# A change to a kernel

A Trainium2 kernel in raw Bass. Each change is traced through the code before it is run; then its result is given, and at the end why.

## The inputs

From the reference program:

~~~python
kernel_name = 'mk_seq_postln_d1_jaxref_r8_f4a712'
_drawn_inputs = setup_inputs
def setup_inputs(seed: int=0):
    np.random.seed(seed)
    _w = jnp.asarray
    def _L0_attn_setup():
        import jax, jax.numpy as jnp
        import numpy as np
        B, T, DM = (2, 256, 128)
        DH = 128
        NH = DM // DH
        ROTARY_BASE = 10000.0
        def fractional_rope(x, base):
            dh = x.shape[-1]
            rot, skip = jnp.split(x, 2, axis=-1)
            width = rot.shape[-1]
            half = width // 2
            t = rot.shape[-2]
            positions = jnp.arange(t)[:, None]
            dims = jnp.arange(half)
            ang_freqs = jnp.power(base, -dims / half)[None, :]
            radians = positions * ang_freqs
            cos = jnp.cos(radians).astype(x.dtype)
            sin = jnp.sin(radians).astype(x.dtype)
            even, odd = jnp.split(rot, 2, axis=-1)
            r_even = even * cos - odd * sin
            r_odd = even * sin + odd * cos
            return jnp.concatenate([r_even, r_odd, skip], axis=-1)
        key = jax.random.key(seed)
        ks = jax.random.split(key, 5)
        scale = (1.0 / DM) ** 0.5
        x = jax.random.normal(ks[0], (B, T, DM), dtype=jnp.float32)
        wq = jax.random.normal(ks[1], (NH, DM, DH), dtype=jnp.float32) * scale
        wk = jax.random.normal(ks[2], (NH, DM, DH), dtype=jnp.float32) * scale
        wv = jax.random.normal(ks[3], (NH, DM, DH), dtype=jnp.float32) * scale
        wo = jax.random.normal(ks[4], (NH * DH, DM), dtype=jnp.float32) * (1.0 / (NH * DH)) ** 0.5
        return {'x': x, 'wq': wq, 'wk': wk, 'wv': wv, 'wo': wo}
    _L0_attn_in = _L0_attn_setup()
    def _L0_ffn_setup():
        import jax, jax.numpy as jnp
        import numpy as np
        def _binarize(w):
            alpha = jax.lax.stop_gradient(jnp.mean(jnp.abs(w), axis=1, keepdims=True))
            bw = alpha * jnp.sign(w)
            return w + jax.lax.stop_gradient(bw - w)
        key = jax.random.key(seed)
        k1, k2, k3, k4, k5 = jax.random.split(key, 5)
        D, H = (128, 512)
        x = jax.random.normal(k1, (64, 196, D), dtype=jnp.float32)
        w1 = jax.random.normal(k2, (H, D), dtype=jnp.float32) * 0.02
        b1 = jax.random.normal(k3, (H,), dtype=jnp.float32) * 0.02
        w2 = jax.random.normal(k4, (D, H), dtype=jnp.float32) * 0.02
        b2 = jax.random.normal(k5, (D,), dtype=jnp.float32) * 0.02
        return {'x': x, 'w1': w1, 'b1': b1, 'w2': w2, 'b2': b2}
    _L0_ffn_in = _L0_ffn_setup()
    _d = {'L0_attn_x': _L0_attn_in['x'], 'L0_attn_wq': _L0_attn_in['wq'], 'L0_attn_wk': _L0_attn_in['wk'], 'L0_attn_wv': _L0_attn_in['wv'], 'L0_attn_wo': _L0_attn_in['wo'], 'L0_ffn_w1': _L0_ffn_in['w1'], 'L0_ffn_b1': _L0_ffn_in['b1'], 'L0_ffn_w2': _L0_ffn_in['w2'], 'L0_ffn_b2': _L0_ffn_in['b2']}
    _x0 = _d['L0_attn_x']
    _d['L0_attn_x'] = jax.random.normal(jax.random.fold_in(jax.random.key(seed), 1), (8, 1024, 128), dtype=_x0.dtype)
    del _x0
    return _d
def setup_inputs(seed=0):
    import zlib
    import numpy as np
    out = dict(_drawn_inputs(seed))
    spreads = {}
    factors = {'L0_attn_wq': 6.157, 'L0_attn_wk': 6.087, 'L0_ffn_b1': 8.0, 'L0_ffn_b2': 2.786}
    for name, (base, spread) in spreads.items():
        noise = np.random.default_rng([zlib.crc32(name.encode()), seed]).standard_normal(out[name].shape)
        drawn = base * np.exp(spread * noise) if base else spread * noise
        out[name] = jnp.asarray(drawn.astype(out[name].dtype))
    for name, factor in factors.items():
        out[name] = (out[name] * factor).astype(out[name].dtype)
    return out
~~~

## The kernel

This version passes the check below. Parts that the changes do not touch are left out, as marked.

~~~python
import numpy as np
import concourse.bass as bass
from concourse import mybir
from contextlib import ExitStack
F32 = mybir.dt.float32
F32R = mybir.dt.float32r
BF16 = mybir.dt.bfloat16
ALU = mybir.AluOpType
ACT = mybir.ActivationFunctionType
AX = mybir.AxisListType
LN_EPS = 1e-5
MASKED = -1e30
def attention_ffn_kernel(nc, x, wq, wk, wv, wo, w1, b1, w2, b2, cos_t, sin_t, out):
    B, T, D = x.shape
    H = w1.shape[0]
    P = 128
    NT = T // P
    NF = H // P
    BANK = 512
    TG = BANK // P
    NG = NT // TG
    ROT = D // 2
    HALF = ROT // 2
    ROW = [P * (r * (r + 1) // 2) for r in range(NT + 1)]
    KEYS = [TG * (g + 1) for g in range(NG)]
    NPT = sum(KEYS)
    ACT_PT = NPT - 4
    DVE_PT = NPT - ACT_PT
    LN_STEPS = 9
    FACTOR_STEPS = 7
    MEAN, VAR, RSTD = 2, 7, 8
    ctx = ExitStack()
    with ctx:
        def sb(name, shape, dt=F32):
            return ctx.enter_context(nc.sbuf_tensor(name, shape, dt))
        def sem(name):
            return ctx.enter_context(nc.semaphore(name))
# ... lines 38 to 40 left out
        minus_half = sb("minus_half", [P, NT])
# ... lines 42 to 82 left out
        res1 = sb("res1", [P, NT, D])
        stat1 = sb("stat1", [P, NT, 6])
        ln1 = sb("ln1", [P, LN_STEPS, NT])
# ... lines 86 to 92 left out
        res2 = sb("res2", [P, NT, D])
        stat2 = sb("stat2", [P, NT, 6])
        ln2 = sb("ln2", [P, LN_STEPS, NT])
        y_out = sb("y_out", [P, NT, D])
        wide = [ctx.enter_context(nc.psum_tensor(f"wide{i}", [P, 2 * BANK], F32)) for i in range(2)]
        turn = [ctx.enter_context(nc.psum_tensor(f"turn{i}", [P, BANK], F32)) for i in range(2)]
        acc = [ctx.enter_context(nc.psum_tensor(f"acc{i}", [P, BANK], F32)) for i in range(2)]
        s_wqk_in, s_table_in, s_w_in = sem("s_wqk_in"), sem("s_table_in"), sem("s_w_in")
        s_xq_in, s_xa_in, s_stored = sem("s_xq_in"), sem("s_xa_in"), sem("s_stored")
# ... lines 102 to 110 left out
        s_max, s_rinv, s_res1, s_stat1, s_x1 = sem("s_max"), sem("s_rinv"), sem("s_res1"), sem("s_stat1"), sem("s_x1")
        s_probT_dve, s_hid_lo_dve, s_factors = sem("s_probT_dve"), sem("s_hid_lo_dve"), sem("s_factors")
        s_stats_tail = sem("s_stats_tail")
        s_rstd = sem("s_rstd")
        s_x1T_lo, s_hid_hi, s_res2, s_stat2, s_y = sem("s_x1T_lo"), sem("s_hid_hi"), sem("s_res2"), sem("s_stat2"), sem("s_y")
        s_rot_add, s_hid_lo, s_ln1, s_ln2 = sem("s_rot_add"), sem("s_hid_lo"), sem("s_ln1"), sem("s_ln2")
        def at(per, c, k):
            return per * c[0] + (per * c[1] + k)
        def run_steps(eng, step):
            for b in range(-1, 4):
                step(b)
            with eng.Fori(4, B - 1) as b:
                step(b)
            step(B - 1)
        def halves(h):
            return slice(h * BANK, (h + 1) * BANK)
        def tiles(h):
            return range(TG * h, TG * (h + 1))
        x1_last = xq
        z5, z6, z7 = (B - 3, 0), (B - 2, 0), (B - 1, 0)
        def stages(b):
            if not isinstance(b, int):
                return True, True, True, True, True
            return b < B - 1, b >= 0, b >= 1, b >= 2, b >= 3
        block = ctx.enter_context(nc.Block())
        @block.sync
        def _(sp):
            sp.dma_start(xq[:, :, :], x[0].rearrange("(n p) d -> p n d", p=P)).then_inc(s_xq_in, 16)
            sp.dma_start(wqk[:, 0:D], wq[0]).then_inc(s_wqk_in, 16)
            sp.dma_start(wqk[:, D:2 * D], wk[0]).then_inc(s_wqk_in, 16)
            sp.dma_start(cos_sb[:, :, :, :], cos_t).then_inc(s_table_in, 16)
            sp.dma_start(sin_sb[:, :, :, :], sin_t).then_inc(s_table_in, 16)
            sp.dma_start(wv_sb[:, :], wv[0]).then_inc(s_w_in, 16)
            sp.dma_start(wo_sb[:, :], wo).then_inc(s_w_in, 16)
            sp.dma_start(w1_sb[:, :, :], w1.rearrange("(p f) d -> p f d", f=NF)).then_inc(s_w_in, 16)
            sp.dma_start(w2_sb[:, :], w2).then_inc(s_w_in, 16)
            sp.dma_start(b1_sb[:, :], b1.rearrange("(p f) -> p f", f=NF)).then_inc(s_w_in, 16)
            sp.dma_start(b2_sb[:, :], b2.rearrange("(p a) -> p a", a=1)).then_inc(s_w_in, 16)
            def step(b):
                has_q, has_a, _, _, has_z = stages(b)
                if has_q and has_a:
                    sp.wait_ge(s_xT, at(NG, (b, 0), NG))
                    sp.dma_start(xq[:, :, :], x[b + 1].rearrange("(n p) d -> p n d", p=P)).then_inc(s_xq_in, 16)
                if has_a:
                    if not (isinstance(b, int) and b == 0):
                        sp.wait_ge(s_res1, at(NT, (b, 0), 0))
                    sp.dma_start(xa[:, :, :], x[b].rearrange("(n p) d -> p n d", p=P)).then_inc(s_xa_in, 16)
                if has_z:
                    sp.wait_ge(s_y, at(1, (b, -3), 1))
                    sp.dma_start(out[b - 3].rearrange("(n p) d -> p n d", p=P), y_out[:, :, :]).then_inc(s_stored, 16)
            run_steps(sp, step)
            for c in (z5, z6):
                sp.wait_ge(s_y, at(1, c, 1))
                sp.dma_start(out[c[0]].rearrange("(n p) d -> p n d", p=P), y_out[:, :, :]).then_inc(s_stored, 16)
            for h in range(NG):
                sp.wait_ge(s_y, at(1, z7, h + 1))
                sp.dma_start(out[B - 1][halves(h), :].rearrange("(n p) d -> p n d", p=P),
                             y_out[:, TG * h:TG * (h + 1), :]).then_inc(s_stored, 16)
            sp.wait_ge(s_stored, 16 * (B - 1 + NG))
        @block.gpsimd
        def _(pool):
            pool.memset(ident[:, :], 0.0).then_inc(s_const, 1)
            pool.memset(ident_bf[:, :], 0.0).then_inc(s_const, 1)
            pool.memset(mask_bf[:, :], 0.0).then_inc(s_const, 1)
            for c, value in ((minus_half[:, :], -0.5), (halves_c[:, :, :], 0.5), (inv_d_c[:, :], 1.0 / D),
                             (eps_c[:, :], LN_EPS)):
                pool.memset(c, value).then_inc(s_const, 1)
            pool.wait_ge(s_const, 7)
            for m in (ident, ident_bf):
                pool.affine_select(out=m[:, :], in_=m[:, :], compare_op=ALU.not_equal, fill=1.0,
                                   base=0, pattern=[[-1, P]], channel_multiplier=1).then_inc(s_const, 1)
            pool.affine_select(out=mask_bf[:, :], in_=mask_bf[:, :], compare_op=ALU.is_ge, fill=MASKED,
                               base=0, pattern=[[-1, P]], channel_multiplier=1).then_inc(s_const, 1)
            def norm_factors(stat, ln, done, c):
                def after(n):
                    pool.wait_ge(done, at(LN_STEPS, c, n))
                mean_e, m2_e, mean_o, m2_o = (stat[:, :, j] for j in (1, 2, 4, 5))
                total, diff, mean, half, m2, part, half2, var, rstd = (ln[:, j, :] for j in range(LN_STEPS))
                pool.tensor_tensor(total, mean_e, mean_o, ALU.add).then_inc(done, 1)
                pool.tensor_tensor(diff, mean_e, mean_o, ALU.subtract).then_inc(done, 1)
                pool.tensor_tensor(m2, m2_e, m2_o, ALU.add).then_inc(done, 1)
                after(2)
                pool.tensor_tensor(ln[:, 2:4, :], ln[:, 0:2, :], halves_c[:, :, :], ALU.mult).then_inc(done, 1)
                after(3)
                pool.tensor_tensor(part, m2, inv_d_c[:, :], ALU.mult).then_inc(done, 1)
                after(4)
                pool.tensor_tensor(half2, half, half, ALU.mult).then_inc(done, 1)
                after(6)
                pool.tensor_tensor(var, part, half2, ALU.add).then_inc(done, 1)
                after(7)
                pool.tensor_tensor(var, var, eps_c[:, :], ALU.add).then_inc(done, 1)
                after(8)
                pool.tensor_tensor(rstd, var, minus_half[:, :], ALU.pow).then_inc(done, 1)
            def step(b):
                has_q, has_a, has_f, has_o, has_z = stages(b)
                q, f, z = (b, 1), (b, -1), (b, -3)
                if has_z:
                    pool.wait_ge(s_stat2, at(1, z, 1))
                    norm_factors(stat2, ln2, s_ln2, z)
                if has_f:
                    pool.wait_ge(s_stat1, at(1, f, 1))
                    norm_factors(stat1, ln1, s_ln1, f)
                if isinstance(b, int) and b == B - 1:
                    pool.wait_ge(s_stat2, at(1, z5, 1))
                    norm_factors(stat2, ln2, s_ln2, z5)
                if has_q:
                    for h in range(NG):
                        rows = slice(2 * TG * h, 2 * TG * (h + 1))
                        pool.wait_ge(s_rot_mul, at(NG, q, h + 1))
                        pool.tensor_tensor(qk_tok[:, rows, 0:ROT], rot_cos[:, rows, :], rot_sin[:, rows, :],
                                           ALU.add).then_inc(s_rot_add, 1)
                if has_f:
                    for j in range(0, NF, 2 if not has_q else 1):
                        pool.wait_ge(s_hid_hi, at(NF, f, j + 1))
                        pool.tensor_tensor(hid_lo[:, j, :], hid[:, j, :], hid_hi[:, j, :].bitcast(F32),
                                           ALU.subtract).then_inc(s_hid_lo, 1)
            run_steps(pool, step)
            def rstd(ln, h, n, k=1):
                pool.wait_ge(s_factors, FACTOR_STEPS * (n + 1))
                ts = slice(TG * h, TG * (h + k))
                pool.tensor_tensor(ln[:, RSTD, ts], ln[:, VAR, ts], minus_half[:, ts], ALU.pow).then_inc(s_rstd, 1)
            def hidden_low(h):
                for j in range(0, NF, 2):
                    pool.wait_ge(s_hid_hi, at(NF, z7, NF * h + j + 1))
                    pool.tensor_tensor(hid_lo[:, j, halves(h)], hid[:, j, halves(h)],
                                       hid_hi[:, j, halves(h)].bitcast(F32), ALU.subtract).then_inc(s_hid_lo, 1)
            rstd(ln1, 0, 0)
            rstd(ln1, 1, 1)
            hidden_low(0)
            hidden_low(1)
            rstd(ln2, 0, 2, NG)
            rstd(ln2, 0, 3)
            rstd(ln2, 1, 4)
        def slot_of_probT(g, j):
            return sum(KEYS[:g]) + j
        @block.tensor
        def _(pe):
            pe.wait_ge(s_const, 10)
            def setup_turn_wv():
                pe.wait_ge(s_w_in, 16 * 6)
                pe.transpose(acc[1][:, 0:P], wv_sb[:, :], ident[:, :]).then_inc(s_prep_pe, 1)
            def setup_turn_sgn1():
                pe.wait_ge(s_prep, 1)
                for f in range(NF):
                    ins = pe.transpose(acc[0][:, f * P:(f + 1) * P], sgn1[:, f, :], ident[:, :])
                ins.then_inc(s_prep_pe, 1)
            def setup_wvo():
                pe.wait_ge(s_prep, 2)
                pe.matmul(acc[1][:, P:P + D], wvT[:, :], wo_sb[:, :], start=True, stop=True).then_inc(s_prep_pe, 1)
            def setup_turn_sgn2():
                pe.wait_ge(s_prep, 4)
                blocks = sgn2[:, :].rearrange("d (p f) -> d f p", f=NF)
                for f in range(NF):
                    ins = pe.transpose(acc[1][:, f * P:(f + 1) * P], blocks[:, f, :], ident[:, :])
                ins.then_inc(s_prep_pe, 1)
            def step(b):
                has_q, has_a, has_f, has_o, has_z = stages(b)
                q, a, f, o, z = (b, 1), (b, 0), (b, -1), (b, -2), (b, -3)
                def scores(r):
# ... lines 270 to 288 left out
                    ins.then_inc(s_score, 1)
                def turn_x1(h):
                    pe.wait_ge(s_x1, at(NG, f, h + 1))
                    wait_probT_read(1, h)
                    for t in range(TG):
                        ins = pe.transpose(turn[h][:, t * P:(t + 1) * P], x1[:, TG * h + t, :], ident[:, :])
                    ins.then_inc(s_x1T, 1)
                def wait_probT_read(g, j):
                    u = slot_of_probT(g, j)
                    if u < ACT_PT:
                        pe.wait_ge(s_probT_act, at(ACT_PT, a, u + 1))
                    else:
                        pe.wait_ge(s_probT_dve, at(DVE_PT, a, u + 1 - ACT_PT))
                def turn_prob(g, j):
                    u = slot_of_probT(g, j)
                    pe.wait_ge(s_exp, at(NT, a, TG * (g + 1)))
                    if g == 1 and j in (0, 1) and has_o:
                        pe.wait_ge(s_res2, at(NG, o, j + 1))
                    elif g == 1 and j in (0, 1):
                        pe.wait_ge(s_xT_lo, at(NG, q, j + 1))
                    elif g == 1 and j in (2, 3) and has_f:
                        pe.wait_ge(s_x1T_lo, at(NG, f, j - 1))
                    elif u >= 2:
                        wait_probT_read(g if j >= 2 else g - 1, j - 2 if j >= 2 else KEYS[g - 1] - 2 + j)
# ... lines 313 to 317 left out
                def weigh(g, j, c):
# ... lines 319 to 325 left out
                    else:
                        pe.wait_ge(s_probT_dve, at(DVE_PT, c, u + 1 - ACT_PT))
                    lo = max(j - TG * g, 0) * P
                    ins = pe.matmul(acc[g][:, lo:BANK], xa[:, j, :], probT[g][:, j, lo:BANK],
# ... lines 330 to 332 left out
                def project_out(g, c):
                    pe.wait_ge(s_px_out, at(NG, c, g + 1))
                    for t in range(TG):
                        ins = pe.matmul(acc[g][:, t * D:(t + 1) * D], pxT[:, g, t * P:(t + 1) * P], wvo[:, :],
                                        start=True, stop=True)
                    ins.then_inc(s_proj, 1)
                def turn_x(h):
# ... lines 340 to 344 left out
                    ins.then_inc(s_xT, 1)
                def up(j):
                    if j == 0:
                        pe.wait_ge(s_x1T_hi, at(NG, f, NG))
                        pe.wait_ge(s_x1T_lo, at(NG, f, NG))
                    if j >= 2:
                        pe.wait_ge(s_gelu, at(NF, f, j - 1))
                    elif has_q:
                        pe.wait_ge(s_rot_mul, at(NG, q, j + 1))
                        pe.wait_ge(s_skip, at(NG, q, j + 1))
                    else:
                        pe.wait_ge(s_exp, at(NT, a, NT - 1 + j))
                    for h in range(NG):
                        cols = slice(h * BANK, (h + 1) * BANK)
                        pe.matmul(wide[j % 2][:, cols], sgn1T[:, j, :], x1T_hi[:, cols], start=True, stop=False)
                        ins = pe.matmul(wide[j % 2][:, cols], sgn1T[:, j, :], x1T_lo[:, cols], start=False, stop=True)
                    ins.then_inc(s_up, 1)
# ... lines 362 to 373 left out
                def down(h):
                    pe.wait_ge(s_res1, at(NT, f, TG * (h + 1)))
                    cols = slice(h * BANK, (h + 1) * BANK)
                    for j in range(NF):
                        pe.wait_ge(s_hid_hi, at(NF, o, j + 1))
                        pe.wait_ge(s_hid_lo, at(NF, o, j + 1))
                        pe.matmul(acc[h][:, :], sgn2T[:, j, :], hid_hi[:, j, cols], start=j == 0, stop=False)
                        ins = pe.matmul(acc[h][:, :], sgn2T[:, j, :], hid_lo[:, j, cols], start=False, stop=j == NF - 1)
                    ins.then_inc(s_down, 1)
                def turn_qk(n):
# ... lines 384 to 393 left out
                    ins.then_inc(s_qkT, 1)
                def turn_y(h):
                    pe.wait_ge(s_y_out, at(NG, o, h + 1))
                    if has_q:
                        pe.wait_ge(s_xT_lo, at(NG, q, h + 1))
                    else:
                        wait_probT_read(0, KEYS[0] - 2 + h)
                    for t in range(TG):
                        me = slice((TG * h + t) * P, (TG * h + t + 1) * P)
                        ins = pe.transpose(turn[h][:, t * P:(t + 1) * P], yT[:, me], ident[:, :])
                    ins.then_inc(s_yT, 1)
# ... lines 405 to 494 left out
            def weigh(j):
                pe.wait_ge(s_probT_dve if slot_of_probT(1, j) >= ACT_PT else s_probT_act,
                           at(DVE_PT, z7, slot_of_probT(1, j) + 1 - ACT_PT) if slot_of_probT(1, j) >= ACT_PT
                           else at(ACT_PT, z7, slot_of_probT(1, j) + 1))
# ... lines 499 to 503 left out
            def down(j, h, dst, pool_count, dve_count):
                if j % 2 == 0:
                    pe.wait_ge(s_hid_lo, pool_count)
                else:
                    pe.wait_ge(s_hid_lo_dve, dve_count)
                pe.matmul(dst, sgn2T[:, j, :], hid_hi[:, j, halves(h)], start=j == 0, stop=False)
                ins = pe.matmul(dst, sgn2T[:, j, :], hid_lo[:, j, halves(h)], start=False, stop=j == NF - 1)
                if j == NF - 1:
                    ins.then_inc(s_down, 1)
            def turn_y(h, c):
                pe.wait_ge(s_y_out, at(NG, c, h + 1))
                for t in range(TG):
                    me = slice((TG * h + t) * P, (TG * h + t + 1) * P)
                    ins = pe.transpose(turn[h][:, t * P:(t + 1) * P], yT[:, me], ident[:, :])
                ins.then_inc(s_yT, 1)
            def turn_x1(h):
                pe.wait_ge(s_x1, at(NG, z7, h + 1))
                for t in range(TG):
                    ins = pe.transpose(turn[h][:, t * P:(t + 1) * P], x1_last[:, TG * h + t, :], ident[:, :])
                ins.then_inc(s_x1T, 1)
            def up(h):
                pe.wait_ge(s_x1T_hi, at(NG, z7, h + 1))
                pe.wait_ge(s_x1T_lo, at(NG, z7, h + 1))
                for j in range(NF):
                    if h > 0:
                        pe.wait_ge(s_gelu, at(NF, z7, j + 1))
                    bank = wide[j % 2][:, halves(j // 2)]
                    pe.matmul(bank, sgn1T[:, j, :], x1T_hi[:, halves(h)], start=True, stop=False)
                    pe.matmul(bank, sgn1T[:, j, :], x1T_lo[:, halves(h)], start=False, stop=True).then_inc(s_up, 1)
            for j in range(KEYS[1]):
                weigh(j)
            pe.wait_ge(s_probT_dve, at(DVE_PT, z7, DVE_PT - 1))
            turn_x1(0)
            pe.wait_ge(s_px_out, at(NG, z7, 2))
            for t in range(TG):
                ins = pe.matmul(acc[1][:, t * D:(t + 1) * D], pxT[:, 1, t * P:(t + 1) * P], wvo[:, :],
                                start=True, stop=True)
            ins.then_inc(s_proj, 1)
            pe.wait_ge(s_gelu, at(NF, z6, 3))
            for j in range(NF):
                for h in range(NG):
                    down(j, h, wide[0][:, halves(h)], at(NF, z6, j // 2 + 1), j // 2 + 1)
            pe.wait_ge(s_y_out, at(NG, z6, NG))
            pe.wait_ge(s_gelu, at(NF, z6, NF))
            up(0)
            pe.wait_ge(s_x1T_lo, at(NG, z7, 1))
            turn_y(0, z6)
            pe.wait_ge(s_probT_dve, at(DVE_PT, z7, DVE_PT))
            turn_y(1, z6)
            pe.wait_ge(s_res2, at(NG, z6, 2))
            turn_x1(1)
            up(1)
            for h in range(NG):
                pe.wait_ge(s_res1, at(NT, z7, TG * (h + 1)))
                for j in range(NF):
                    n = 2 * (h + 1) + j // 2 + 1
                    down(j, h, acc[h][:, :], at(NF, z6, n), n)
            pe.wait_ge(s_res2, at(NG, z6, 1))
            turn_y(0, z7)
            pe.wait_ge(s_x1T_lo, at(NG, z7, NG))
            turn_y(1, z7)
        @block.scalar
        def _(act):
            def step(b):
                has_q, has_a, has_f, has_o, has_z = stages(b)
                q, a, f, o, z = (b, 1), (b, 0), (b, -1), (b, -2), (b, -3)
                def exponentials(r):
                    if r == 0 and not (isinstance(b, int) and b == 0):
                        act.wait_ge(s_rinv, at(1, a, 0))
                    act.wait_ge(s_max, at(NT, a, r + 1))
                    act.activation(prob[:, ROW[r]:ROW[r + 1]], wide[r % 2][:, 0:(r + 1) * P], ACT.Exp,
                                   bias=negmax[:, r:r + 1], accum_out=rowsum[:, r:r + 1]).then_inc(s_exp, 1)
                def probT_out(g, j):
                    act.wait_ge(s_probT, at(NPT, a, slot_of_probT(g, j) + 1))
                    lo = max(j - TG * g, 0) * P
                    act.activation(probT[g][:, j, lo:BANK], turn[j % 2][:, lo:BANK], ACT.Copy).then_inc(s_probT_act, 1)
                def high_part(dst, src, ready, per, c, k, done):
                    act.wait_ge(ready, at(per, c, k))
                    act.activation(dst, src, ACT.Copy).then_inc(done, 1)
                def gelu(j):
                    act.wait_ge(s_up, at(NF, f, j + 1))
                    act.activation(hid[:, j, :], wide[j % 2][:, :], ACT.Gelu, bias=b1_sb[:, j:j + 1],
                                   scale=alpha1[:, j:j + 1]).then_inc(s_gelu, 1)
                def px_out(g, c):
                    act.wait_ge(s_px, at(NG, c, g + 1))
                    act.activation(pxT[:, g, :], acc[g][:, :], ACT.Copy).then_inc(s_px_out, 1)
                def y_out_half(h):
                    act.wait_ge(s_down, at(NG, o, h + 1))
                    act.activation(yT[:, halves(h)], acc[h][:, :], ACT.Identity, bias=b2_sb[:, 0:1],
                                   scale=alpha2[:, 0:1]).then_inc(s_y_out, 1)
                def skipped(h):
                    act.wait_ge(s_rot_mul, at(NG, q, h + 1))
                    act.activation(qk_tok[:, 2 * TG * h:2 * TG * (h + 1), ROT:D],
                                   wide[h][:, :].rearrange("p (n d) -> p n d", d=D)[:, :, ROT:D],
                                   ACT.Copy).then_inc(s_skip, 1)
                def qkT_high(n):
                    high_part(qkT_hi[:, n % 2, halves(n // 2)], turn[n % 2][:, :], s_qkT, 2 * NG, q, n + 1, s_qkT_hi)
# ... lines 601 to 650 left out
                    qkT_high(3)
            run_steps(act, step)
            def y_out_half(h, src, c):
                act.wait_ge(s_down, at(NG, c, h + 1))
                act.activation(yT[:, halves(h)], src, ACT.Identity, bias=b2_sb[:, 0:1],
                               scale=alpha2[:, 0:1]).then_inc(s_y_out, 1)
            def x1T_high(h):
                act.wait_ge(s_x1T, at(NG, z7, h + 1))
                act.activation(x1T_hi[:, halves(h)], turn[h][:, :], ACT.Copy).then_inc(s_x1T_hi, 1)
            def gelu(h):
                for j in range(NF):
                    act.wait_ge(s_up, at(NF, z7, NF * h + j + 1))
                    act.activation(hid[:, j, halves(h)], wide[j % 2][:, halves(j // 2)], ACT.Gelu,
                                   bias=b1_sb[:, j:j + 1], scale=alpha1[:, j:j + 1]).then_inc(s_gelu, 1)
            act.wait_ge(s_px, at(NG, z7, 2))
            act.activation(pxT[:, 1, :], acc[1][:, :], ACT.Copy).then_inc(s_px_out, 1)
            x1T_high(0)
            for h in range(NG):
                y_out_half(h, wide[0][:, halves(h)], z6)
            gelu(0)
            x1T_high(1)
            gelu(1)
            for h in range(NG):
                y_out_half(h, acc[h][:, :], z7)
        @block.vector
        def _(dve):
            dve.wait_ge(s_wqk_in, 32)
            dve.tensor_scalar(wqk[:, 0:D], wqk[:, 0:D], 1.0 / D, None, ALU.mult).then_inc(s_prep_dve, 1)
            dve.wait_ge(s_prep_dve, 1)
            dve.tensor_copy(wqk_hi[:, :], wqk[:, :]).then_inc(s_prep_dve, 1)
            dve.wait_ge(s_prep_dve, 2)
            dve.tensor_tensor(wqk_lo[:, :], wqk[:, :], wqk_hi[:, :].bitcast(F32), ALU.subtract).then_inc(s_prep_dve, 1)
            def setup_signs1():
                dve.wait_ge(s_w_in, 16 * 6)
                dve.tensor_scalar(neg1[:, :, :], w1_sb[:, :, :], 0.0, None, ALU.is_lt).then_inc(s_prep_dve, 1)
                dve.tensor_scalar(neg2[:, :], w2_sb[:, :], 0.0, None, ALU.is_lt).then_inc(s_prep_dve, 1)
                dve.wait_ge(s_prep_dve, 5)
                dve.scalar_tensor_tensor(sgn1[:, :, :], w1_sb[:, :, :], 0.0, neg1[:, :, :], ALU.is_gt,
                                         ALU.subtract).then_inc(s_prep, 1)
            def setup_wvT():
                dve.wait_ge(s_prep_pe, 1)
                dve.tensor_copy(wvT[:, :], acc[1][:, 0:P]).then_inc(s_prep, 1)
            def setup_signs2():
                dve.scalar_tensor_tensor(sgn2[:, :], w2_sb[:, :], 0.0, neg2[:, :], ALU.is_gt,
                                         ALU.subtract).then_inc(s_prep, 1)
                dve.wait_ge(s_prep_pe, 2)
                dve.tensor_copy(sgn1T[:, :, :].rearrange("p f m -> p (f m)"), acc[0][:, :])
            def setup_wvo():
                dve.wait_ge(s_prep_pe, 3)
                dve.tensor_copy(wvo[:, :], acc[1][:, P:P + D]).then_inc(s_prep, 1)
            def setup_magnitudes():
                dve.tensor_reduce(sum1[:, :], w1_sb[:, :, :], axis=AX.X, op=ALU.add, apply_absolute_value=True).then_inc(s_prep_dve, 1)
                dve.tensor_reduce(sum2[:, :], w2_sb[:, :], axis=AX.X, op=ALU.add, apply_absolute_value=True).then_inc(s_prep_dve, 1)
            def setup_last():
                dve.wait_ge(s_prep_dve, 7)
                dve.tensor_scalar(alpha1[:, :], sum1[:, :], 1.0 / D, None, ALU.mult)
                dve.tensor_scalar(alpha2[:, :], sum2[:, :], 1.0 / H, None, ALU.mult)
                dve.wait_ge(s_prep_pe, 4)
                dve.tensor_copy(sgn2T[:, :, :].rearrange("p f m -> p (f m)"), acc[1][:, :]).then_inc(s_weights, 1)
            def hidden_low(j, n, cols=slice(0, T)):
                dve.wait_ge(s_hid_hi, at(NF, z6, n))
                dve.tensor_tensor(hid_lo[:, j, cols], hid[:, j, cols], hid_hi[:, j, cols].bitcast(F32),
                                  ALU.subtract).then_inc(s_hid_lo_dve, 1)
            def step(b):
                has_q, has_a, has_f, has_o, has_z = stages(b)
                q, a, f, o, z = (b, 1), (b, 0), (b, -1), (b, -2), (b, -3)
                def row_max(r):
                    dve.wait_ge(s_score, at(NT, a, r + 1))
                    dve.tensor_reduce(negmax[:, r:r + 1], wide[r % 2][:, 0:(r + 1) * P], axis=AX.X, op=ALU.max,
                                      negate=True).then_inc(s_max, 1)
                def low_part(dst, src, high, ready, per, c, k, done):
                    dve.wait_ge(ready, at(per, c, k))
                    dve.tensor_tensor(dst, src, high.bitcast(F32), ALU.subtract).then_inc(done, 1)
                def probT_copy(g, j):
                    dve.wait_ge(s_probT, at(NPT, a, slot_of_probT(g, j) + 1))
                    lo = max(j - TG * g, 0) * P
                    dve.tensor_copy(probT[g][:, j, lo:BANK], turn[j % 2][:, lo:BANK]).then_inc(s_probT_dve, 1)
                def hidden_high(j, c):
                    dve.wait_ge(s_gelu, at(NF, c, j + 1))
                    dve.tensor_copy(hid_hi[:, j, :], hid[:, j, :]).then_inc(s_hid_hi, 1)
                def rotate(h):
# ... lines 732 to 740 left out
                    dve.tensor_tensor(rot_sin[:, rows, HALF:ROT], pairs[:, :, 0:HALF], sin_h[:, :, HALF:ROT],
                                      ALU.mult).then_inc(s_rot_mul, 1)
                def residual1(g, c):
                    dve.wait_ge(s_proj, at(NG, c, g + 1))
                    dve.wait_ge(s_rinv, at(1, c, 1))
                    if g == 0 and has_f:
                        dve.wait_ge(s_x1, at(NG, f, NG))
                    for t in range(TG * g, TG * (g + 1)):
                        c = t - TG * g
                        dve.scalar_tensor_tensor(res1[:, t, :], acc[g][:, c * D:(c + 1) * D], rinv[:, t:t + 1],
                                                 xa[:, t, :], ALU.mult, ALU.add).then_inc(s_res1, 1)
                def residual2(h):
                    dve.wait_ge(s_yT, at(NG, o, h + 1))
                    if h == 0 and has_z:
                        dve.wait_ge(s_y, at(1, z, 1))
                    dve.tensor_tensor(res2[:, TG * h:TG * (h + 1), :],
                                      turn[h][:, :].rearrange("p (n d) -> p n d", d=D),
                                      x1[:, TG * h:TG * (h + 1), :], ALU.add).then_inc(s_res2, 1)
                def statistics(res, stat, ready, per, c, done):
                    dve.wait_ge(ready, at(per, c, per))
                    for t in range(NT):
                        ins = dve.bn_stats(stat[:, t, :], res[:, t, :])
                    ins.then_inc(done, 1)
                def normalize(dst, res, ln, t):
                    return dve.tensor_scalar(dst[:, t, :], res[:, t, :], ln[:, MEAN, t:t + 1],
                                             ln[:, RSTD, t:t + 1], ALU.subtract, ALU.mult)
                def qkT_low(n):
                    h, j = n // 2, n % 2
                    low_part(qkT_lo[:, j, halves(h)], turn[j][:, :], qkT_hi[:, j, halves(h)],
                             s_qkT_hi, 2 * NG, q, n + 1, s_qkT_lo)
                def norm2_out(c, first=False):
                    dve.wait_ge(s_ln2, at(LN_STEPS, c, LN_STEPS))
                    if not first:
                        dve.wait_ge(s_stored, at(16, c, 0))
                    for t in range(NT):
                        ins = normalize(y_out, res2, ln2, t)
                    ins.then_inc(s_y, 1)
                if has_o:
                    hidden_high(3, o)
# ... lines 780 to 819 left out
                if has_f:
                    dve.wait_ge(s_ln1, at(LN_STEPS, f, LN_STEPS))
                    if has_o:
                        dve.wait_ge(s_res2, at(NG, o, NG))
                    for h in range(NG):
                        for t in range(TG * h, TG * (h + 1)):
                            ins = normalize(x1, res1, ln1, t)
                        ins.then_inc(s_x1, 1)
                if has_a:
                    dve.wait_ge(s_exp, at(NT, a, NT))
                    if has_f:
                        dve.wait_ge(s_res1, at(NT, f, NT))
                    dve.reciprocal(rinv[:, :], rowsum[:, :]).then_inc(s_rinv, 1)
                if has_q:
                    rotate(0)
                if has_f:
                    for h in range(NG):
                        low_part(x1T_lo[:, halves(h)], turn[h][:, :], x1T_hi[:, halves(h)], s_x1T_hi, NG, f, h + 1, s_x1T_lo)
                if has_q:
                    rotate(1)
                if last:
                    statistics(res2, stat2, s_res2, NG, z5, s_stat2)
                if has_a:
                    residual1(0, a)
                    for j in range(4, 8):
                        probT_copy(1, j)
                if last:
                    norm2_out(z5)
                if has_f:
                    hidden_high(0, f)
                    hidden_high(1, f)
                if has_f and not has_q:
                    hidden_low(1, 2)
                if has_q:
                    qkT_low(0)
                    qkT_low(1)
                if has_f:
                    hidden_high(2, f)
                if has_q:
                    qkT_low(2)
                    qkT_low(3)
            run_steps(dve, step)
            def bn(stat, res, h):
                for t in tiles(h):
                    ins = dve.bn_stats(stat[:, t, :], res[:, t, :])
                ins.then_inc(s_stats_tail, 1)
            def factors(stat, ln, h, n, k=1):
                ts = slice(TG * h, TG * (h + k))
                def after(i):
                    dve.wait_ge(s_factors, FACTOR_STEPS * n + i)
                dve.wait_ge(s_stats_tail, n + 1)
                mean_e, m2_e, mean_o, m2_o = (stat[:, ts, j] for j in (1, 2, 4, 5))
                total, diff, mean, _, m2, square, _, var, _ = (ln[:, j, ts] for j in range(LN_STEPS))
                dve.tensor_tensor(total, mean_e, mean_o, ALU.add).then_inc(s_factors, 1)
                dve.tensor_tensor(diff, mean_e, mean_o, ALU.subtract).then_inc(s_factors, 1)
                dve.tensor_tensor(m2, m2_e, m2_o, ALU.add).then_inc(s_factors, 1)
                after(1)
                dve.tensor_scalar(mean, total, 0.5, None, ALU.mult).then_inc(s_factors, 1)
                after(2)
                dve.scalar_tensor_tensor(square, diff, 0.25, diff, ALU.mult, ALU.mult).then_inc(s_factors, 1)
                after(5)
                dve.scalar_tensor_tensor(var, m2, 1.0 / D, square, ALU.mult, ALU.add).then_inc(s_factors, 1)
                after(6)
                dve.tensor_scalar(var, var, LN_EPS, None, ALU.add).then_inc(s_factors, 1)
            def normalized(dst, res, ln, h):
                for t in tiles(h):
                    ins = dve.tensor_scalar(dst[:, t, :], res[:, t, :], ln[:, MEAN, t:t + 1],
                                            ln[:, RSTD, t:t + 1], ALU.subtract, ALU.mult)
                return ins
            def residual2(h, c, x1):
                dve.wait_ge(s_yT, at(NG, c, h + 1))
                dve.tensor_tensor(res2[:, TG * h:TG * (h + 1), :], turn[h][:, :].rearrange("p (n d) -> p n d", d=D),
                                  x1[:, TG * h:TG * (h + 1), :], ALU.add).then_inc(s_res2, 1)
            def norm2(c, n):
                dve.wait_ge(s_res2, at(NG, c, NG))
                for t in range(NT):
                    ins = dve.bn_stats(stat2[:, t, :], res2[:, t, :])
                ins.then_inc(s_stats_tail, 1)
                factors(stat2, ln2, 0, n, NG)
            def norm2_out(c, n):
                dve.wait_ge(s_rstd, n + 1)
                dve.wait_ge(s_stored, at(16, c, 0))
                normalized(y_out, res2, ln2, 0)
                normalized(y_out, res2, ln2, 1).then_inc(s_y, 1)
            def hidden(h):
                for j in range(NF):
                    dve.wait_ge(s_gelu, at(NF, z7, NF * h + j + 1))
                    dve.tensor_copy(hid_hi[:, j, halves(h)], hid[:, j, halves(h)]).then_inc(s_hid_hi, 1)
                    if j % 2 == 1:
                        hidden_low(j, NF * (h + 1) + j + 1, halves(h))
            def x1T_low(h):
                dve.wait_ge(s_x1T_hi, at(NG, z7, h + 1))
                dve.tensor_tensor(x1T_lo[:, halves(h)], turn[h][:, :], x1T_hi[:, halves(h)].bitcast(F32),
                                  ALU.subtract).then_inc(s_x1T_lo, 1)
            dve.wait_ge(s_res1, at(NT, z7, TG))
            bn(stat1, res1, 0)
            factors(stat1, ln1, 0, 0)
            dve.wait_ge(s_gelu, at(NF, z6, NF))
            dve.tensor_copy(hid_hi[:, NF - 1, :], hid[:, NF - 1, :]).then_inc(s_hid_hi, 1)
            dve.wait_ge(s_rstd, 1)
            normalized(x1_last, res1, ln1, 0).then_inc(s_x1, 1)
            hidden_low(NF - 1, NF)
            x1T_low(0)
            dve.wait_ge(s_proj, at(NG, z7, 2))
            for t in tiles(1):
                c = t - TG
                dve.scalar_tensor_tensor(res1[:, t, :], acc[1][:, c * D:(c + 1) * D], rinv[:, t:t + 1],
                                         xa[:, t, :], ALU.mult, ALU.add).then_inc(s_res1, 1)
            dve.wait_ge(s_res1, at(NT, z7, NT))
            bn(stat1, res1, 1)
            factors(stat1, ln1, 1, 1)
            dve.wait_ge(s_rstd, 2)
            normalized(x1_last, res1, ln1, 1).then_inc(s_x1, 1)
            dve.wait_ge(s_y, at(1, z5, 1))
            residual2(0, z6, x1)
            residual2(1, z6, x1)
            hidden(0)
            x1T_low(1)
            norm2(z6, 2)
            hidden(1)
            norm2_out(z6, 2)
            dve.wait_ge(s_y, at(1, z6, 1))
            for h in range(NG):
                residual2(h, z7, x1_last)
                dve.wait_ge(s_res2, at(NG, z7, h + 1))
                bn(stat2, res2, h)
                factors(stat2, ln2, h, 3 + h)
                dve.wait_ge(s_rstd, 4 + h)
                if h == 0:
                    dve.wait_ge(s_stored, at(16, z7, 0))
                normalized(y_out, res2, ln2, h).then_inc(s_y, 1)
def rotation_tables(T, D, base=10000.0):
    P = 128
    half = D // 4
    freqs = np.power(np.float32(base), -np.arange(half, dtype=np.float32) / np.float32(half), dtype=np.float32)
    radians = np.arange(T, dtype=np.float32)[:, None] * freqs[None, :]
    cos, sin = np.cos(radians), np.sin(radians)
    tables = []
    for halves in ((cos, cos), (-sin, sin)):
        rows = np.concatenate(halves, axis=1).reshape(T // P, P, 1, 2 * half)
        tables.append(np.ascontiguousarray(np.broadcast_to(rows, (T // P, P, 2, 2 * half)).transpose(1, 0, 2, 3)))
    return tables
_INS = ['L0_attn_x', 'L0_attn_wq', 'L0_attn_wk', 'L0_attn_wv', 'L0_attn_wo',
        'L0_ffn_w1', 'L0_ffn_b1', 'L0_ffn_w2', 'L0_ffn_b2']
def kernel(**inputs):
# ... lines 965 to 970 left out
    for name, a in given.items():
        arrays[f"in_{name}_dram"] = a
        args.append(nc.dram_tensor(f"in_{name}_dram", a.shape, mybir.dt.from_np(a.dtype), kind="ExternalInput").ap())
    shape = given['L0_attn_x'].shape
    args.append(nc.dram_tensor("out_0_dram", shape, F32, kind="ExternalOutput").ap())
# ... lines 976 to 979 left out
~~~

## The check

Each version is built for the chip and then run in the instruction-level simulator with its race detector on. The run must end, and the outputs must be finite and agree with the reference within bounds. A version can fail by a data race, a semaphore race, a deadlock, NaN or inf, wrong values, a read of memory that it has not written, or a refusal by the build. The simulator fills memory that was never written with NaN and refuses most reads of bytes that still belong to an earlier tile. The race detector takes semaphore waits and drains, with what follows from them, as order. Queue order serves between TensorE's matmuls and transposes, except in the row-tile case below; on another engine it does not order a compute instruction's write after an earlier compute instruction's read, whatever the distance. It also counts as data races, when nothing orders them, two engines on one PSUM bank and 32-partition quadrant, reads included; two matmuls from different row tiles of one tiling mode into one bank and quadrant; and two Pool instructions in which different Q7 cores both read or both write the same 16 partitions, the cores being counted from each operand's start partition. A wait on an engine's compute instruction covers its earlier compute instructions. Most reads of SBUF or PSUM bytes last written under another tensor's name are refused, padding included.

## Change 1, to the kernel above

~~~diff
--- before.py
+++ after.py
@@ -201,6 +201,10 @@
                 pool.tensor_tensor(var, var, eps_c[:, :], ALU.add).then_inc(done, 1)
                 after(8)
                 pool.tensor_tensor(rstd, var, minus_half[:, :], ALU.pow).then_inc(done, 1)
+            def rstd(ln, h, n, k=1):
+                pool.wait_ge(s_factors, FACTOR_STEPS * (n + 1))
+                ts = slice(TG * h, TG * (h + k))
+                pool.tensor_tensor(ln[:, RSTD, ts], ln[:, VAR, ts], minus_half[:, ts], ALU.pow).then_inc(s_rstd, 1)
             def step(b):
                 has_q, has_a, has_f, has_o, has_z = stages(b)
                 q, f, z = (b, 1), (b, -1), (b, -3)
@@ -220,21 +224,18 @@
                         pool.tensor_tensor(qk_tok[:, rows, 0:ROT], rot_cos[:, rows, :], rot_sin[:, rows, :],
                                            ALU.add).then_inc(s_rot_add, 1)
                 if has_f:
+                    if isinstance(b, int) and b == B - 1:
+                        rstd(ln1, 0, 0)
                     for j in range(0, NF, 2 if not has_q else 1):
                         pool.wait_ge(s_hid_hi, at(NF, f, j + 1))
                         pool.tensor_tensor(hid_lo[:, j, :], hid[:, j, :], hid_hi[:, j, :].bitcast(F32),
                                            ALU.subtract).then_inc(s_hid_lo, 1)
             run_steps(pool, step)
-            def rstd(ln, h, n, k=1):
-                pool.wait_ge(s_factors, FACTOR_STEPS * (n + 1))
-                ts = slice(TG * h, TG * (h + k))
-                pool.tensor_tensor(ln[:, RSTD, ts], ln[:, VAR, ts], minus_half[:, ts], ALU.pow).then_inc(s_rstd, 1)
             def hidden_low(h):
                 for j in range(0, NF, 2):
                     pool.wait_ge(s_hid_hi, at(NF, z7, NF * h + j + 1))
                     pool.tensor_tensor(hid_lo[:, j, halves(h)], hid[:, j, halves(h)],
                                        hid_hi[:, j, halves(h)].bitcast(F32), ALU.subtract).then_inc(s_hid_lo, 1)
-            rstd(ln1, 0, 0)
             rstd(ln1, 1, 1)
             hidden_low(0)
             hidden_low(1)
@@ -546,22 +547,20 @@
             pe.wait_ge(s_y_out, at(NG, z6, NG))
             pe.wait_ge(s_gelu, at(NF, z6, NF))
             up(0)
+            pe.wait_ge(s_probT_dve, at(DVE_PT, z7, DVE_PT))
+            turn_x1(1)
             pe.wait_ge(s_x1T_lo, at(NG, z7, 1))
             turn_y(0, z6)
-            pe.wait_ge(s_probT_dve, at(DVE_PT, z7, DVE_PT))
+            up(1)
             turn_y(1, z6)
-            pe.wait_ge(s_res2, at(NG, z6, 2))
-            turn_x1(1)
-            up(1)
             for h in range(NG):
                 pe.wait_ge(s_res1, at(NT, z7, TG * (h + 1)))
                 for j in range(NF):
                     n = 2 * (h + 1) + j // 2 + 1
                     down(j, h, acc[h][:, :], at(NF, z6, n), n)
-            pe.wait_ge(s_res2, at(NG, z6, 1))
-            turn_y(0, z7)
-            pe.wait_ge(s_x1T_lo, at(NG, z7, NG))
-            turn_y(1, z7)
+            for h in range(NG):
+                pe.wait_ge(s_res2, at(NG, z6, h + 1))
+                turn_y(h, z7)
         @block.scalar
         def _(act):
             def step(b):
@@ -657,8 +656,8 @@
             def x1T_high(h):
                 act.wait_ge(s_x1T, at(NG, z7, h + 1))
                 act.activation(x1T_hi[:, halves(h)], turn[h][:, :], ACT.Copy).then_inc(s_x1T_hi, 1)
-            def gelu(h):
-                for j in range(NF):
+            def gelu(h, blocks):
+                for j in blocks:
                     act.wait_ge(s_up, at(NF, z7, NF * h + j + 1))
                     act.activation(hid[:, j, halves(h)], wide[j % 2][:, halves(j // 2)], ACT.Gelu,
                                    bias=b1_sb[:, j:j + 1], scale=alpha1[:, j:j + 1]).then_inc(s_gelu, 1)
@@ -667,9 +666,10 @@
             x1T_high(0)
             for h in range(NG):
                 y_out_half(h, wide[0][:, halves(h)], z6)
-            gelu(0)
+            gelu(0, range(2))
             x1T_high(1)
-            gelu(1)
+            gelu(0, range(2, NF))
+            gelu(1, range(NF))
             for h in range(NG):
                 y_out_half(h, acc[h][:, :], z7)
         @block.vector
@@ -707,6 +707,28 @@
                 dve.tensor_scalar(alpha2[:, :], sum2[:, :], 1.0 / H, None, ALU.mult)
                 dve.wait_ge(s_prep_pe, 4)
                 dve.tensor_copy(sgn2T[:, :, :].rearrange("p f m -> p (f m)"), acc[1][:, :]).then_inc(s_weights, 1)
+            def statistics_tail(stat, res, h):
+                for t in tiles(h):
+                    ins = dve.bn_stats(stat[:, t, :], res[:, t, :])
+                ins.then_inc(s_stats_tail, 1)
+            def factors(stat, ln, h, n, k=1):
+                ts = slice(TG * h, TG * (h + k))
+                def after(i):
+                    dve.wait_ge(s_factors, FACTOR_STEPS * n + i)
+                dve.wait_ge(s_stats_tail, n + 1)
+                mean_e, m2_e, mean_o, m2_o = (stat[:, ts, j] for j in (1, 2, 4, 5))
+                total, diff, mean, _, m2, square, _, var, _ = (ln[:, j, ts] for j in range(LN_STEPS))
+                dve.tensor_tensor(total, mean_e, mean_o, ALU.add).then_inc(s_factors, 1)
+                dve.tensor_tensor(diff, mean_e, mean_o, ALU.subtract).then_inc(s_factors, 1)
+                dve.tensor_tensor(m2, m2_e, m2_o, ALU.add).then_inc(s_factors, 1)
+                after(1)
+                dve.tensor_scalar(mean, total, 0.5, None, ALU.mult).then_inc(s_factors, 1)
+                after(2)
+                dve.scalar_tensor_tensor(square, diff, 0.25, diff, ALU.mult, ALU.mult).then_inc(s_factors, 1)
+                after(5)
+                dve.scalar_tensor_tensor(var, m2, 1.0 / D, square, ALU.mult, ALU.add).then_inc(s_factors, 1)
+                after(6)
+                dve.tensor_scalar(var, var, LN_EPS, None, ALU.add).then_inc(s_factors, 1)
             def hidden_low(j, n, cols=slice(0, T)):
                 dve.wait_ge(s_hid_hi, at(NF, z6, n))
                 dve.tensor_tensor(hid_lo[:, j, cols], hid[:, j, cols], hid_hi[:, j, cols].bitcast(F32),
@@ -844,7 +866,9 @@
                     for j in range(4, 8):
                         probT_copy(1, j)
                 if last:
-                    norm2_out(z5)
+                    dve.wait_ge(s_res1, at(NT, z7, TG))
+                    statistics_tail(stat1, res1, 0)
+                    factors(stat1, ln1, 0, 0)
                 if has_f:
                     hidden_high(0, f)
                     hidden_high(1, f)
@@ -859,28 +883,6 @@
                     qkT_low(2)
                     qkT_low(3)
             run_steps(dve, step)
-            def bn(stat, res, h):
-                for t in tiles(h):
-                    ins = dve.bn_stats(stat[:, t, :], res[:, t, :])
-                ins.then_inc(s_stats_tail, 1)
-            def factors(stat, ln, h, n, k=1):
-                ts = slice(TG * h, TG * (h + k))
-                def after(i):
-                    dve.wait_ge(s_factors, FACTOR_STEPS * n + i)
-                dve.wait_ge(s_stats_tail, n + 1)
-                mean_e, m2_e, mean_o, m2_o = (stat[:, ts, j] for j in (1, 2, 4, 5))
-                total, diff, mean, _, m2, square, _, var, _ = (ln[:, j, ts] for j in range(LN_STEPS))
-                dve.tensor_tensor(total, mean_e, mean_o, ALU.add).then_inc(s_factors, 1)
-                dve.tensor_tensor(diff, mean_e, mean_o, ALU.subtract).then_inc(s_factors, 1)
-                dve.tensor_tensor(m2, m2_e, m2_o, ALU.add).then_inc(s_factors, 1)
-                after(1)
-                dve.tensor_scalar(mean, total, 0.5, None, ALU.mult).then_inc(s_factors, 1)
-                after(2)
-                dve.scalar_tensor_tensor(square, diff, 0.25, diff, ALU.mult, ALU.mult).then_inc(s_factors, 1)
-                after(5)
-                dve.scalar_tensor_tensor(var, m2, 1.0 / D, square, ALU.mult, ALU.add).then_inc(s_factors, 1)
-                after(6)
-                dve.tensor_scalar(var, var, LN_EPS, None, ALU.add).then_inc(s_factors, 1)
             def normalized(dst, res, ln, h):
                 for t in tiles(h):
                     ins = dve.tensor_scalar(dst[:, t, :], res[:, t, :], ln[:, MEAN, t:t + 1],
@@ -901,8 +903,8 @@
                 dve.wait_ge(s_stored, at(16, c, 0))
                 normalized(y_out, res2, ln2, 0)
                 normalized(y_out, res2, ln2, 1).then_inc(s_y, 1)
-            def hidden(h):
-                for j in range(NF):
+            def hidden(h, blocks):
+                for j in blocks:
                     dve.wait_ge(s_gelu, at(NF, z7, NF * h + j + 1))
                     dve.tensor_copy(hid_hi[:, j, halves(h)], hid[:, j, halves(h)]).then_inc(s_hid_hi, 1)
                     if j % 2 == 1:
@@ -911,14 +913,15 @@
                 dve.wait_ge(s_x1T_hi, at(NG, z7, h + 1))
                 dve.tensor_tensor(x1T_lo[:, halves(h)], turn[h][:, :], x1T_hi[:, halves(h)].bitcast(F32),
                                   ALU.subtract).then_inc(s_x1T_lo, 1)
-            dve.wait_ge(s_res1, at(NT, z7, TG))
-            bn(stat1, res1, 0)
-            factors(stat1, ln1, 0, 0)
+            dve.wait_ge(s_rstd, 1)
+            normalized(x1_last, res1, ln1, 0).then_inc(s_x1, 1)
             dve.wait_ge(s_gelu, at(NF, z6, NF))
             dve.tensor_copy(hid_hi[:, NF - 1, :], hid[:, NF - 1, :]).then_inc(s_hid_hi, 1)
-            dve.wait_ge(s_rstd, 1)
-            normalized(x1_last, res1, ln1, 0).then_inc(s_x1, 1)
             hidden_low(NF - 1, NF)
+            dve.wait_ge(s_ln2, at(LN_STEPS, z5, LN_STEPS))
+            dve.wait_ge(s_stored, at(16, z5, 0))
+            normalized(y_out, res2, ln2, 0)
+            normalized(y_out, res2, ln2, 1).then_inc(s_y, 1)
             x1T_low(0)
             dve.wait_ge(s_proj, at(NG, z7, 2))
             for t in tiles(1):
@@ -926,27 +929,29 @@
                 dve.scalar_tensor_tensor(res1[:, t, :], acc[1][:, c * D:(c + 1) * D], rinv[:, t:t + 1],
                                          xa[:, t, :], ALU.mult, ALU.add).then_inc(s_res1, 1)
             dve.wait_ge(s_res1, at(NT, z7, NT))
-            bn(stat1, res1, 1)
+            statistics_tail(stat1, res1, 1)
             factors(stat1, ln1, 1, 1)
             dve.wait_ge(s_rstd, 2)
             normalized(x1_last, res1, ln1, 1).then_inc(s_x1, 1)
+            hidden(0, range(2))
+            x1T_low(1)
+            hidden(0, range(2, NF))
             dve.wait_ge(s_y, at(1, z5, 1))
             residual2(0, z6, x1)
             residual2(1, z6, x1)
-            hidden(0)
-            x1T_low(1)
             norm2(z6, 2)
-            hidden(1)
+            hidden(1, range(2))
             norm2_out(z6, 2)
+            hidden(1, range(2, NF))
             dve.wait_ge(s_y, at(1, z6, 1))
             for h in range(NG):
                 residual2(h, z7, x1_last)
                 dve.wait_ge(s_res2, at(NG, z7, h + 1))
-                bn(stat2, res2, h)
+                statistics_tail(stat2, res2, h)
                 factors(stat2, ln2, h, 3 + h)
+            dve.wait_ge(s_stored, at(16, z7, 0))
+            for h in range(NG):
                 dve.wait_ge(s_rstd, 4 + h)
-                if h == 0:
-                    dve.wait_ge(s_stored, at(16, z7, 0))
                 normalized(y_out, res2, ln2, h).then_inc(s_y, 1)
 def rotation_tables(T, D, base=10000.0):
     P = 128
~~~

### Trace

1. Hunks in order.
- Pool: `rstd` is defined before `step`, and `rstd(ln1, 0, 0)` moves into step B-1 before the `hid_lo` loop (`s_factors`, `s_rstd`, `ln1`).
- PE tail: after `up(0)` come the `s_probT_dve` wait and `turn_x1(1)`, then `turn_y(0, z6)`, `up(1)`, `turn_y(1, z6)`. The wait on `s_res2` z6,2 before `turn_x1(1)` goes. The final `turn_y(h, z7)` wait on `s_res2` z6,h+1 (turn[0], turn[1]).
- ACT: `gelu(0)` is split around `x1T_high(1)`.
- DVE: `statistics_tail` and `factors` are defined earlier. In step B-1 `norm2_out(z5)` gives way to half-0 statistics of z7.
- DVE tail: x1_last half 0 comes first, and y_out of z5 is written after `hidden_low(NF - 1, NF)`. `hidden(0)` is split around `x1T_low(1)` and precedes the z6 residuals. `hidden(1)` is split around `norm2_out(z6, 2)`. The last normalizations form their own loop.

2. Constants: B=8, T=1024, NT=8, NG=2, NF=4, TG=4, BANK=512. z5=(5,0), z6=(6,0), z7=(7,0). `at(NF, z7, k)` = 28+k and `at(NG, z7, k)` = 14+k.

3. Does the Pool's early `rstd(ln1, 0, 0)` stall step 7? It waits on `s_factors` >= 7, which `factors(stat1, ln1, 0, 0)` supplies in DVE's step 7. There it stands after the `probT_copy(1, j)` loop and before `hidden_high(0, f)`. The Pool's only later work in that step is `hid_lo`, which needs `hidden_high`, so nothing before `factors` on DVE's printed path needs Pool output from after the `rstd`. The earlier Pool item, `norm_factors(stat2, ln2, s_ln2, z5)`, needs `s_stat2`, which DVE increments before `residual1`. No cycle appears here.

4. Are the early half-0 statistics ordered against the old contents of stat1 and ln1? The Pool's reads of stat1 for f=6 are covered by DVE's `dve.wait_ge(s_ln1, at(LN_STEPS, f, LN_STEPS))`. DVE's own reads of ln1 while normalizing x1 are covered by `residual1(0, a)` waiting on `s_x1` for f, half 2. The data wait `s_res1` at(8, z7, 4) = 60 is met by `residual1(0, a)`. The inner waits count 1, 2, 5, 6, and the Pool's 7 matches FACTOR_STEPS. Ordered.

5. y_out for z5 now comes later. `s_ln2` at(9, z5, 9) is met by the Pool in step 7. `s_stored` >= 80 covers the stores of 0 to 4, which SP issues through step 7. res2 and ln2 of z5 must survive until then: the next writer of res2, `residual2(0, z6, x1)`, follows `dve.wait_ge(s_y, at(1, z5, 1))`, and ln2 is rewritten later still. The counts of `s_y` keep their order z5, z6, z7.

6. PE turn[1]. `turn_x1(1)` overwrites turn[1], last read by the `probT_copy` of j=7, and the wait on `s_probT_dve` at full DVE_PT precedes it. Its `s_x1` >= 16 comes from DVE after `rstd(ln1, 1, 1)`. On DVE's side this needs `s_proj`, which PE issued earlier, and `x1T_low(0)`, which needs `turn_x1(0)`, issued earlier too. `turn_y(0, z6)` overwrites turn[0] after `s_x1T_lo` z7,1. That DVE read followed the ACT copy through `s_x1T_hi`, so both readers are done. `turn_y(1, z6)` follows `up(1)`, whose first waits are `s_x1T_hi` and `s_x1T_lo` at 16, covering both turn[1] readers. Banks are clear.

7. Is the split gelu a cycle? `up(0)` makes `s_up` 29..32 with no gelu wait. ACT does gelu 29 and 30, then `x1T_high(1)` on `s_x1T` 16, then 31 and 32, then half 1. `up(1)` waits for `s_x1T_lo` 16, which DVE makes after `hidden(0, range(2))`, needing only gelu 29 and 30. Then its j=0..3 waits need `s_gelu` 29..32, all reachable. The wide banks are read by gelu before reuse. This part runs.

8. DVE next: `hidden(0, range(2, NF))` brings `s_hid_hi` to 32. `residual2(0, z6, x1)` needs `s_yT` from `turn_y(0, z6)`; `residual2(1, z6, x1)` needs `turn_y(1, z6)` after `up(1)`. Both are reachable. `norm2(z6, 2)` makes `s_factors` reach 21, and stat2 was released by the z5 `s_ln2` wait. Then `hidden(1, range(2))` takes `s_hid_hi` to 33 and 34, with gelu 33 and 34 available from `up(1)`.

9. Next on DVE is `norm2_out(z6, 2)`, which waits `dve.wait_ge(s_rstd, n + 1)`, that is 3. Who makes the third `s_rstd`? The Pool's unchanged tail is `rstd(ln1, 1, 1)`, `hidden_low(0)`, `hidden_low(1)`, `rstd(ln2, 0, 2, NG)`. The first increment came in step 7 and the second is `rstd(ln1, 1, 1)`; the third follows `hidden_low(1)`.

10. Pool `hidden_low(0)`: j=0 waits `s_hid_hi` 29, j=2 waits 31; both are met. `hidden_low(1)`: j=0 waits 28+4+0+1 = 33, met. j=2 waits 28+4+2+1 = 35. The 35th increment is the `tensor_copy` for j=2 of half 1, in `hidden(1, range(2, NF))`, which DVE issues only after `norm2_out(z6, 2)`. So DVE waits on `s_rstd` 3 while the Pool waits on `s_hid_hi` 35, and neither comes first.

11. Could the base count of `s_hid_hi` be above 28, letting 35 pass? The printed steps make four per batch, 0..6, the last being the tail's NF-1 copy: 7×4 = 28. Part of DVE's step is left out, but the old tail's waits (`hidden_low(j, NF * (h + 1) + j + 1, ...)` against base 24) use that same base. In the old order all of `hidden(1)` came before `norm2_out(z6, 2)`, so 35 was reachable; the split removed that.

12. Does another engine release it? `s_rstd` is incremented only in Pool `rstd`, and `s_hid_hi` only on DVE. PE stops in the z7 half-1 `down` at j=2 for lack of `s_hid_lo`, and SP waits on `s_y` for z6. None of them feeds the cycle.

13. Remaining places: the final `turn_y(h, z7)` waits on `s_res2` per half, which covers each turn bank's reader. ACT's yT rewrite for z7 follows `s_down`, issued after `turn_y(1, z6)`. hid's rewrite for z7 follows `s_up`, issued after every z6 `down`. No race is seen ahead of the stall.

14. Weighing: steps 9 and 10 give a cycle that holds on every schedule, since both queues are in order and both waits are exact. No earlier fault was found on the printed lines. The forecast is that the run will stop with DVE at `s_rstd` >= 3 and the Pool at `s_hid_hi` >= 35.

Verdict before the run: it deadlocks (chance of passing: 2 in 100).

### Result

The version deadlocked.

~~~text
DeadlockException: Deadlock detected!
simulate(): machine quiescent with 18 timeline(s) still parked — deadlock:
  Core 0: DVE waits for PL, PL waits for DVE.
  The program has branches, so an instruction said to be still to come may never run.
  Core 0: DVE is stuck at I-3609 (EventSemaphore, just before kernel.py:888): s_rstd (Sem143) is 2 and must be >= 3. PL I-415 (TensorTensor, kernel.py:207) would add 1, but comes 1 instru
~~~

## Trying a fix

Steps 9 and 10 found this fault: DVE stuck at `s_rstd` 2, needing 3, is `norm2_out(z6, 2)`, and PL I-415 is the `pow` in `rstd(ln2, 0, 2, NG)`. The Pool must issue it before `hidden_low(1)`; moving it there keeps DVE's new split. The message is cut.

~~~diff
--- before.py
+++ after.py
@@ -239,6 +239,6 @@
             rstd(ln1, 1, 1)
             hidden_low(0)
+            rstd(ln2, 0, 2, NG)
             hidden_low(1)
-            rstd(ln2, 0, 2, NG)
             rstd(ln2, 0, 3)
             rstd(ln2, 1, 4)
~~~

The moved `rstd` needs only `s_factors` 21, made by `norm2(z6, 2)` before `hidden(1, range(2))`. That needs `turn_y(1, z6)`, which PE issues before any z7 `down`, so the Pool's later `hidden_low(1)` holds nothing up. The increments of `s_rstd` and `s_hid_lo` keep their order and counts. The remaining risk is a race after the old stall, in the z7 normalizations or turn banks, or in left-out lines; the printed waits cover them. Chance of passing: 90 in 100.

The patched version passed the check.

The passing run confirms that the cycle is gone, and the check found no second fault behind it; the patched version was not run on a chip. "The printed waits cover them" claims too much: printed waits say nothing sure about left-out lines, and for those only the passing run speaks. The patch cures the fault and keeps both DVE splits. It gives up little: the half-1 j=0 subtraction now follows the `pow`. "The Pool must issue it before `hidden_low(1)`" is too strong: only the j=2 pass has to come after it.

## Why change 1 failed

The deciding rule comes from the code: each engine's stream meets its waits in order. In the passing kernel the same Pool order stood, protected by DVE running all of `hidden(1)` before `norm2_out`. A chip would hang too, since the debugging page of the Trainium skill names unsatisfiable semaphore waits as a cause of hangs; this was not run.

The trace in hindsight. The forecast was right. Step 10 decided it, with step 9. The cut message says that the Pool waits for DVE but does not show which wait it is; that it is the one for `s_hid_hi` 35 comes from the count in step 10, and the patch bears it out. The recount gives 14+7 = 21 for `s_factors`, 33 and 35 for the half-1 Pool waits, and 29 then 30 for PE's half-1 `s_hid_lo` waits, so PE does stop at j=2. Step 11 rested partly on left-out DVE lines for the base of 28, supported by the tail's printed waits. Step 3 covered only DVE's printed path in step 7; the message's `s_rstd` of 2 settles that both `ln1` calls completed. The trace named no second fault, and the patched version's pass showed none.

To carry over. When a change puts a wait ahead of instructions that used to precede it on one engine, list what stands ahead of the awaited increment on the other engine's queue, and check that none of it needs, directly or through a further engine, an instruction now placed after the wait.
